# A change to a kernel

A Trainium2 kernel in raw Bass. Each change is traced through the code before it is run; then its result is given, and at the end why.

## The inputs

The reference program's inputs, by name, type and shape:

~~~text
x: float32 [16, 128, 256]
ctx_1024: float32 [16, 128, 256]
L0_xattn_wq: float32 [256, 256]
L0_xattn_bq: float32 [256]
L0_xattn_wk: float32 [256, 256]
L0_xattn_bk: float32 [256]
L0_xattn_wv: float32 [256, 256]
L0_xattn_bv: float32 [256]
L0_ffn_Wg: float32 [256, 8]
L0_ffn_bg: float32 [8]
L0_ffn_W1: float32 [8, 256, 1024]
L0_ffn_b1: float32 [8, 1024]
L0_ffn_W2: float32 [8, 1024, 256]
L0_ffn_b2: float32 [8, 256]
~~~

## The kernel

This version passes the check below. Parts that the changes do not touch are left out, as marked.

~~~python
from contextlib import ExitStack
import concourse.bass as bass
from concourse import mybir
P = 128
ALU = mybir.AluOpType
ACT = mybir.ActivationFunctionType
AX_X = mybir.AxisListType.X
F32 = mybir.dt.float32
F32R = mybir.dt.float32r
F16 = mybir.dt.float16
BF16 = mybir.dt.bfloat16
I32 = mybir.dt.int32
def build_xattn_moe(nc, x, ctx_in, wq, bq, wk, bk, wv, bv, wg, bg, w1, b1, w2, b2, out):
    NB, S, D = x.shape
    NE, _, F = w1.shape
    HEADS = 16
    HD = D // HEADS
    DC = D // P
    FC = F // P
    HC = HEADS // DC
    GH = 4
    NG = HEADS // GH
    VW = 32
    U = 4
    NU = NB // U
    N = NB * S
    TPE = N // P
    ITEM = 2 * P
    ROW = D + NE
    SKIP = 2 * N
    SCALE = 1.0 / HD ** 0.5
    TOPK = 2
    assert S == P and NU >= 2 and NE == 8
    assert HD in (4, 16, 64)
    x_v = x.rearrange("b s d -> s b d")
# ... lines 36 to 39 left out
    table = nc.dram_tensor("token_table", [N, ROW], F32).ap()
    table_v = table.rearrange("(b s) d -> b s d", s=S)
    with ExitStack() as stack:
        def sb(name, shape, dt=F32):
            return stack.enter_context(nc.sbuf_tensor(name, shape, dt))
        def sem(name):
            return stack.enter_context(nc.semaphore(name))
        ident = sb("ident", [P, P])
        head_mask = sb("head_mask", [P, HC])
        earlier = sb("earlier", [P, P], BF16)
# ... lines 50 to 65 left out
        NBR = NE * FC + 2 * DC
# ... lines 67 to 84 left out
        probs = sb("probs", [P, HEADS, P])
        pT = sb("pT", [P, 2, GH, P])
        oT_sb = sb("oT_sb", [P, NG, P])
        inv_sum = sb("inv_sum", [P, HEADS])
        att = sb("att", [P, D])
# ... lines 90 to 94 left out
        xn2 = sb("xn2", [P, D])
        xn2T = sb("xn2T", [P, DC, P])
        lg = sb("lg", [P, U, NE])
        lgs = sb("lgs", [P, U, NE])
# ... lines 99 to 122 left out
        col_f = sb("col_f", [P, TOPK, U])
        hot_s = sb("hot_s", [P, TOPK * U, P], F16)
        hot_c = sb("hot_c", [P, TOPK * U, P], F16)
        ids = sb("ids", [P, NE * TPE])
        ids_f = sb("ids_f", [P, NE * TPE])
        ids_get = sb("ids_get", [P, NE * TPE], I32)
# ... lines 129 to 160 left out
        ps = stack.enter_context(nc.psum_tensor("ps", [P, 8, 512], F32))
        PT, OB, MB = 4, 6, 7
        LG = D
        RK = LG + U * NE
        IDS = 512 - NE * TPE
# ... lines 166 to 190 left out
        exp_s = sem("probs_done")
        pT_ps = sem("pT_in_psum")
        pT_dve = sem("pT_copied_by_dve")
        pT_act = sem("pT_copied_by_act")
        pv_s = sem("pv_in_psum")
        o_sb = sem("oT_in_sbuf")
        o_ps = sem("o_in_psum")
# ... lines 198 to 202 left out
        xn2_out = sem("xn2_stored")
        xn2T_ps = sem("xn2T_in_psum")
        xn2T_sb = sem("xn2T_in_sbuf")
        lg_ps = sem("logits_in_psum")
        lg_read = sem("logits_read")
# ... lines 208 to 211 left out
        pick_s = sem("choices_done")
        rank_read = sem("ranks_read")
        rank_ps = sem("ranks_in_psum")
        hot_s_done = sem("onehots_done")
        ids_ps = sem("ids_in_psum")
        ids_s = sem("ids_added")
        run_s = sem("totals_done")
        cnt_ps = sem("counts_in_psum")
# ... lines 220 to 242 left out
        def wait_alone(eng, signal, value):
            if not isinstance(value, int):
                if eng.engine not in wait_registers:
                    wait_registers[eng.engine] = eng.alloc_register(f"wait_value_{len(wait_registers)}")
                eng.reg_mov(wait_registers[eng.engine], value)
                value = wait_registers[eng.engine]
            eng.wait_ge(consts, 1)
            eng.wait_ge(signal, value)
        def groups(eng, body):
            body(0, False)
            with eng.Fori(1, NU - 1) as q:
                body(q, False)
            body(NU - 1, True)
        @block.sync
        def _(sp):
# ... lines 258 to 269 left out
            def store_cw(q):
                sp.wait_ge(cw_s, q + 1)
                sp.dma_start(table_v[bass.ds(q * U, U), :, D:ROW].rearrange("b s e -> s b e"),
                             cw[:]).then_inc(cw_out, 16)
            def body(q, last):
                for u in range(U):
                    b = q * U + u
                    sp.wait_ge(x1_s, b + 1)
                    sp.dma_start(out_v[bass.ds(b, 1)].rearrange("o s d -> (o s) d"), x1[:]).then_inc(x1_out, 16)
                    sp.wait_ge(xn2_s, b + 1)
                    sp.dma_start(table_v[bass.ds(b, 1), :, 0:D].rearrange("o s d -> (o s) d"),
                                 xn2[:]).then_inc(xn2_out, 16)
                    if not (last and u >= U - 3):
                        sp.wait_ge(xcT_ps, b + 2)
                        sp.dma_start(ctx_sb[(u + 1) % 2][:], ctx_in[bass.ds(b + 3, 1)].rearrange("o s d -> (o s) d")
                                     ).then_inc(ctx_s[(u + 1) % 2], 16)
                    if u == 3 and not (isinstance(q, int) and q == 0):
                        store_cw(q - 1)
            groups(sp, body)
            store_cw(NU - 1)
            sp.wait_ge(x1_out, NB * 16)
            sp.wait_ge(xn2_out, NB * 16)
            sp.wait_ge(cw_out, (NU + 1) * 16)
            sp.wait_ge(gat, 32)
            with sp.Fori(0, NE // 2 - 1) as pair:
# ... lines 295 to 311 left out
        def _(pe):
            def rank_group(q):
                pe.wait_ge(pick_s, q + 1)
                rk = ps[:, PT + 1, RK:RK + U * NE]
                pk = picked[:].rearrange("p u e -> p (u e)")
                pe.matmul(rk, earlier[:], pk, start=True, stop=False)
                for d in range(1, U):
                    pe.matmul(rk[:, d * NE:], ones_bf[:], pk[:, :(U - d) * NE], start=False, stop=False)
                for u in range(U):
                    m = pe.matmul(rk[:, u * NE:(u + 1) * NE], ones_bf[:], run[:], start=False, stop=(u == U - 1))
                m.then_inc(rank_ps, 1)
            def place_ids(q):
                pe.wait_ge(hot_s_done, q + 1)
                for k in range(TOPK * U):
                    m = pe.matmul(ps[:, PT + 1, IDS:512], hot_s[:, k, :], hot_c[:, k, :],
                                  start=(k == 0), stop=(k == TOPK * U - 1))
                m.then_inc(ids_ps, 1)
            def turn_inputs(b, par, loads):
                pe.wait_ge(consts, 1)
                pe.wait_ge(xn_done, b + 1)
                pe.wait_ge(ctx_s[par], loads * 16)
                if isinstance(b, int) and b == 0:
                    pass
                else:
                    pe.wait_ge(v_sb, b)
                for j in range(2 * DC):
                    src = xn if j < DC else ctx_sb[par]
                    m = pe.transpose(ps[:, MB, j * P:(j + 1) * P], src[:, (j % DC) * P:(j % DC + 1) * P], ident[:])
                m.then_inc(xcT_ps, 1)
            def project_qk(b):
                pe.wait_ge(xcT_sb, b + 1)
                if isinstance(b, int) and b == 0:
                    pe.wait_ge(wqk_in, 32)
                for j in range(2 * DC):
                    w = wq_sb if j < DC else wk_sb
                    src = 0 if j < DC else DC
                    for c in range(DC):
                        m = pe.matmul(ps[:, OB, j * P:(j + 1) * P], w[:, c, (j % DC) * P:(j % DC + 1) * P],
                                      xcT[:, src + c, :], start=(c == 0), stop=(c == DC - 1))
                m.then_inc(qk_ps, 1)
            def project_v(b):
                if isinstance(b, int) and b == 0:
                    pe.wait_ge(wv_in, 32)
                for c in range(DC):
                    m = pe.matmul(ps[:, MB, 0:D], xcT[:, DC + c, :], wv_sb[:, c, :],
                                  start=(c == 0), stop=(c == DC - 1))
                m.then_inc(v_ps, 1)
            def scores(b, banks=range(NG)):
                for g in banks:
                    c, first = g * DC // NG, g % (NG // DC) * GH
                    pe.wait_ge(kmask_s, b * DC + c + 1)
                    k_hi, k_lo = (k[:, c, first:first + GH, :] for k in (kmask_hi, kmask_lo))
                    pe.matmul(ps[:, g, :], qk_lo[:, c, :], k_hi, start=True, stop=False)
                    pe.matmul(ps[:, g, :], qk_hi[:, c, :], k_lo, start=False, stop=False)
                    pe.matmul(ps[:, g, :], qk_hi[:, c, :], k_hi, start=False, stop=True).then_inc(s_ps, 1)
            def logits(b, u):
                for c in range(DC):
                    m = pe.matmul(ps[:, PT + 1, LG + u * NE:LG + (u + 1) * NE], xn2T[:, c, :], wg_sb[:, c, :],
                                  start=(c == 0), stop=(c == DC - 1))
                m.then_inc(lg_ps, 1)
            def turn_probs(b, g):
                pe.wait_ge(exp_s, b * NG + g + 1)
                if g >= 2:
                    pe.wait_ge(pT_act if g % 2 else pT_dve, b * (NG // 2) + g // 2)
                elif g == 1 and not (isinstance(b, int) and b == 0):
                    pe.wait_ge(lg_read, b)
                for i in range(GH):
                    m = pe.transpose(ps[:, PT + g % 2, i * P:(i + 1) * P], probs[:, g * GH + i, :], ident[:])
                m.then_inc(pT_ps, 1)
            def times_v(b, g, more1):
                pe.wait_ge(pT_act if g % 2 else pT_dve, b * (NG // 2) + g // 2 + 1)
                if g == 0:
                    pe.wait_ge(v_sb, b + 1)
                    if more1:
                        pe.wait_ge(qk_sb, b + 2)
                for i in range(GH):
                    m = pe.matmul(ps[i * VW:(i + 1) * VW, OB, g * P:(g + 1) * P],
                                  v_ext[:, g * GH + i, :], pT[:, g % 2, i, :], start=True, stop=True,
                                  tile_position=(0, i * VW))
                m.then_inc(pv_s, 1)
            def body(q, last):
                for u in range(U):
                    b = q * U + u
                    more1 = not (last and u >= U - 1)
                    more2 = not (last and u >= U - 2)
                    turn_probs(b, 0)
                    if not (isinstance(q, int) and q == 0 and u == 0):
                        pe.wait_ge(xn2T_sb, b)
                        if u in (1, 3) and not (isinstance(q, int) and q == 0):
                            (rank_group if u == 1 else place_ids)(q - 1)
                        logits(b - 1, (u - 1) % U)
                    if more1:
                        project_v(b + 1)
                    if u in (1, 3) and not (isinstance(q, int) and q == 0):
                        pe.wait_ge(*((rank_read, q) if u == 1 else (ids_s, q + 1)))
                    turn_probs(b, 1)
                    for g in range(NG):
                        times_v(b, g, more1)
                        if g + 2 < NG:
                            turn_probs(b, g + 2)
                    if more1:
                        scores(b + 1, [0])
                    if more2:
                        turn_inputs(b + 2, u % 2, q * (U // 2) + (u // 2 + 2))
                    if more1:
                        scores(b + 1, [1])
                    pe.wait_ge(o_sb, b + 1)
                    for g in range(NG):
                        m = pe.transpose(ps[:, PT, g * P:(g + 1) * P], oT_sb[:, g, :], ident[:])
                    m.then_inc(o_ps, 1)
                    if more2:
                        project_qk(b + 2)
                    if more1:
                        scores(b + 1, range(2, NG))
                    pe.wait_ge(xn2_s, b + 1)
                    for c in range(DC):
                        m = pe.transpose(ps[:, PT + 1, c * P:(c + 1) * P], xn2[:, c * P:(c + 1) * P], ident[:])
                    m.then_inc(xn2T_ps, 1)
            pe.wait_ge(consts, 1)
            pe.wait_ge(small_in, 48)
            pe.transpose(ps[:, PT, 0:NBR], bias_rows[:], ident[0:NBR, 0:NBR]).then_inc(bias_ps, 1)
            turn_inputs(0, 0, 1)
            project_qk(0)
            project_v(0)
            turn_inputs(1, 1, 1)
            scores(0)
            project_qk(1)
            groups(pe, body)
            pe.wait_ge(xn2T_sb, NB)
            logits(NB - 1, U - 1)
            rank_group(NU - 1)
            place_ids(NU - 1)
            pe.wait_ge(run_s, 1)
            pe.matmul(ps[:, PT, 0:NE], ones_bf[:], picks[:], start=True, stop=True).then_inc(cnt_ps, 1)
            g = pe.alloc_register("pe_item")
            pe.reg_mov(g, 1)
            chunks = pe.alloc_register("pe_chunks")
            pe.reg_mov(chunks, 0)
            pairs = pe.alloc_register("pe_pairs")
            pe.reg_mov(pairs, 0)
            def turn_item(k):
                pe.wait_ge(gat, k * 32)
                pe.wait_ge(xt_sb, k)
                for half in range(2):
                    for c in range(DC):
                        m = pe.transpose(ps[:, OB, c * ITEM + half * P:c * ITEM + (half + 1) * P],
                                         rows[half][:, c * P:(c + 1) * P], ident[:])
                m.then_inc(xt_ps, 1)
            pe.wait_ge(lists, 1)
            turn_item(1)
            with pe.Fori(0, NE // 2) as pair:
                for par in range(2):
                    n = pe.value_load(items[0:1, bass.ds(pair * 2 + par, 1)], min_val=2, max_val=N // ITEM)
                    wait_alone(pe, lo1_done, pair * 2 + (par + 1))
                    with pe.Fori(0, n) as _i:
# ... lines 467 to 484 left out
                        for f in range(FC):
                            if f % 2 == 0:
                                pe.wait_ge(h_sb, hp + f // 2 + 3)
                            for half in range(2):
                                y = ps[:, PT + half, 0:D]
                                h_lo_f = hT_lo[:, f, half * P:(half + 1) * P]
                                h_hi_f = hT_hi[:, f, half * P:(half + 1) * P]
# ... lines 492 to 499 left out
        def _(act):
# ... lines 501 to 507 left out
            def copy_xcT(b):
                act.wait_ge(xcT_ps, b + 1)
                act.copy(xcT[:], ps[:, MB, :].rearrange("p (j n) -> p j n", j=2 * DC)).then_inc(xcT_sb, 1)
            def round_weights(par, loads):
                act.wait_ge(w_in[par], loads)
                act.copy(w1_hi[par][:], w1_raw[par][:])
                act.copy(w2_hi[par][:], w2_raw[par][:]).then_inc(hi_done, 1)
            def router_exp(q):
                act.wait_ge(lg_s, q + 1)
                act.activation(ex[:], lgs[:], ACT.Exp).then_inc(ex_s, 1)
            def round_qk(b):
                act.wait_ge(qk_sb, b + 1)
                if not (isinstance(b, int) and b == 0):
                    act.wait_ge(kmask_s, b * DC)
                    act.wait_ge(s_ps, b * NG)
                act.copy(qk_hi[:], qkT[:]).then_inc(qk_hi_s, 1)
            def exp_probs(b, groups_of_heads=range(NG)):
                for g in groups_of_heads:
                    act.wait_ge(max_s, b * NG + g + 1)
                    for h in range(g * GH, (g + 1) * GH):
                        m = act.activation(probs[:, h, :], ps[:, g, (h % GH) * P:(h % GH + 1) * P], ACT.Exp,
                                           bias=negmax[:, h:h + 1])
                    m.then_inc(exp_s, 1)
            def body(q, last):
                for u in range(U):
                    b = q * U + u
                    for g in (1, 3):
                        act.wait_ge(pT_ps, b * NG + g + 1)
                        if g == 3:
                            act.wait_ge(pv_s, b * NG + 2)
                        act.copy(pT[:, 1, :, :], ps[:, PT + 1, :].rearrange("p (i n) -> p i n", i=GH)
                                 ).then_inc(pT_act, 1)
                    act.wait_ge(pv_s, (b + 1) * NG)
                    act.copy(oT_sb[:], ps[:, OB, :].rearrange("p (g n) -> p g n", g=NG)).then_inc(o_sb, 1)
                    if not (last and u >= U - 2):
                        copy_xcT(b + 2)
                    if not (last and u >= U - 1):
                        exp_probs(b + 1, range(NG // 2))
                    if not (last and u >= U - 2):
                        round_qk(b + 2)
                    if not (last and u >= U - 1):
                        exp_probs(b + 1, range(NG // 2, NG))
                    if u == 0 and not (isinstance(q, int) and q == 0):
                        router_exp(q - 1)
                    if last and u == U - 2:
                        round_weights(0, 32)
            act.wait_ge(consts, 1)
            act.activation(act_table[:], minus_half[:, 0:1], ACT.Exp)
            copy_xcT(0)
            round_qk(0)
            copy_xcT(1)
            exp_probs(0)
            round_qk(1)
            groups(act, body)
            router_exp(NU - 1)
            g = act.alloc_register("act_chunks")
            act.reg_mov(g, 0)
            def gelu_item(par):
                k = act.snap(g)
                for f in range(FC):
                    act.wait_ge(h_ps, k + f + 1)
                    if f % 2 == 0:
                        act.wait_ge(h_sb, act.snap(p) + f // 2 + 1)
                    act.activation(h_chunk[:, f % 4, :], ps[:, f % 4, 0:ITEM], ACT.Gelu_apprx_tanh,
                                   bias=bias_now[par][:, f:f + 1]).then_inc(h_act, 1)
                act.reg_add(g, g, FC)
                act.reg_add(p, p, FC // 2)
            def expert(e, pair, par, last):
                n = act.value_load(more_items[0:1, bass.ds(e, 1)], min_val=1, max_val=N // ITEM - 1)
                act.wait_ge(bias_s, e + 1)
                gelu_item(par)
                if not last:
                    round_weights(1 - par, (pair + par + 1) * 32)
                with act.Fori(0, n) as _i:
                    gelu_item(par)
# ... lines 583 to 592 left out
        def _(dve):
            ROUTE_STEPS = 31
            PER_GROUP = 4 * U + ROUTE_STEPS
            FIRST_GROUP = 4 * U + (NU - 2) * (2 * U + 1)
            step = [0]
            base = [0]
            def did(m):
                step[0] += 1
                m.then_inc(dve_step, 1)
            def settle(own=False):
                if own:
                    wait_alone(dve, dve_step, base[0] + step[0])
                else:
                    dve.wait_ge(dve_step, base[0] + step[0])
            def ln1_stats(first, end):
                for b in range(first, end):
                    did(dve.bn_stats(stats[:, b, :], x_all[:, b, :]))
                settle()
                for b in range(first, end):
                    did(dve.bn_aggr(mv[:, b, :], stats[:, b, :]))
                settle()
                did(dve.tensor_copy(mean[:, first:end], mv[:, first:end, 0:1].rearrange("p b o -> p (b o)")))
                dve.tensor_scalar(vare[:, first:end], mv[:, first:end, 1:2].rearrange("p b o -> p (b o)"),
                                  1e-5, None, ALU.add).then_inc(stats_done, 1)
            def normalise(b):
                dve.wait_ge(rstd_done, b // U + 1 if isinstance(b, int) and b < 2 * U else NU)
                if isinstance(b, int) and b == 0:
                    pass
                else:
                    dve.wait_ge(xcT_ps, b)
                dve.tensor_scalar(xn[:], x_all[:, bass.ds(b, 1), :].rearrange("p o d -> p (o d)"),
                                  mean[:, bass.ds(b, 1)], rstd[:, bass.ds(b, 1)],
                                  ALU.subtract, ALU.mult).then_inc(xn_done, 1)
            def copy_qk(b):
                dve.wait_ge(qk_ps, b + 1)
                if not (isinstance(b, int) and b == 0):
                    dve.wait_ge(qk_lo_s, b)
                dve.tensor_tensor(qkT[:], ps[:, OB, :].rearrange("p (j n) -> p j n", j=2 * DC),
                                  bias_cols[:, NE * FC:NBR].unsqueeze(2).to_broadcast([P, 2 * DC, P]),
                                  ALU.add).then_inc(qk_sb, 1)
            def split_qk(b):
                dve.wait_ge(qk_hi_s, b + 1)
                if not (isinstance(b, int) and b == 0):
                    dve.wait_ge(s_ps, b * NG)
                dve.tensor_tensor(qk_lo[:], qkT[:], qk_hi[:].bitcast(F32), ALU.subtract).then_inc(qk_lo_s, 1)
            def copy_v(b):
                dve.wait_ge(v_ps, b + 1)
                if not (isinstance(b, int) and b == 0):
                    dve.wait_ge(pv_s, b * NG)
                dve.tensor_tensor(v_ext[:, :, 0:HD], ps[:, MB, 0:D].rearrange("p (h n) -> p h n", h=HEADS),
                                  bv_bc[:].rearrange("p (h n) -> p h n", h=HEADS), ALU.add).then_inc(v_sb, 1)
            def row_max(b, g):
                dve.wait_ge(s_ps, b * NG + g + 1)
                if g == 0 and not (isinstance(b, int) and b == 0):
                    dve.wait_ge(exp_s, b * NG)
                dve.tensor_reduce(negmax[:, g * GH:(g + 1) * GH],
                                  ps[:, g, :].rearrange("p (h n) -> p h n", h=GH),
                                  AX_X, ALU.max, negate=True).then_inc(max_s, 1)
            def body(q, last):
                step[0] = 0
                base[0] = first_steps + (0 if isinstance(q, int) and q == 0 else
                                         q * PER_GROUP + FIRST_GROUP - PER_GROUP)
                for u in range(U):
                    b = q * U + u
                    more1 = not (last and u >= U - 1)
                    more2 = not (last and u >= U - 2)
                    for g in (0, 2):
                        dve.wait_ge(pT_ps, b * NG + g + 1)
                        if g == 2:
                            dve.wait_ge(pv_s, b * NG + 1)
                        dve.tensor_copy(pT[:, 0, :, :], ps[:, PT, :].rearrange("p (i n) -> p i n", i=GH)
                                        ).then_inc(pT_dve, 1)
                        if g == 0 and not (isinstance(q, int) and q == 0 and u == 0):
                            read_logits(b - 1, (u - 1) % U)
                            if u in (1, 3) and not (isinstance(q, int) and q == 0):
                                (route_ranks if u == 1 else route_add)(q - 1)
                        if g == 0 and more1:
                            split_qk(b + 1)
                        if g == 0 and more2:
                            normalise(b + 2)
                        if not (isinstance(q, int) and q == 0):
                            route(q - 1, u, g // 2)
                    if more1:
                        copy_v(b + 1)
                    if not (isinstance(q, int) and q == 0):
                        route(q - 1, u, 2)
                    if more1:
                        row_max(b + 1, 0)
                        row_max(b + 1, 1)
                    dve.wait_ge(o_ps, b + 1)
                    o_v = ps[:, PT, :].rearrange("p (h w) -> p h w", w=VW)
                    did(dve.reciprocal(inv_sum[:], o_v[:, :, HD:HD + 1].rearrange("p h o -> p (h o)")))
                    settle()
                    did(dve.tensor_tensor(att[:].rearrange("p (h n) -> p h n", h=HEADS), o_v[:, :, 0:HD],
                                          inv_sum[:].unsqueeze(2).to_broadcast([P, HEADS, HD]), ALU.mult))
                    settle()
                    if not (isinstance(q, int) and q == 0 and u == 0):
                        dve.wait_ge(x1_out, b * 16)
                    dve.tensor_tensor(x1[:], att[:], x_all[:, bass.ds(b, 1), :].rearrange("p o d -> p (o d)"),
                                      ALU.add).then_inc(x1_s, 1)
                    dve.wait_ge(x1_s, b + 1)
                    did(dve.bn_stats(stats2[:], x1[:]))
                    settle(own=True)
                    did(dve.bn_aggr(mv2[:], stats2[:]))
                    settle()
                    dve.tensor_scalar(vare2[:], mv2[:, 1:2], 1e-5, None, ALU.add).then_inc(var2_s, 1)
                    if more2:
                        copy_qk(b + 2)
                    dve.wait_ge(rstd2_s, b + 1)
                    if not (isinstance(q, int) and q == 0 and u == 0):
                        dve.wait_ge(xn2_out, b * 16)
                    dve.tensor_scalar(xn2[:], x1[:], mv2[:, 0:1], rstd2[:], ALU.subtract, ALU.mult).then_inc(xn2_s, 1)
                    if more1:
                        row_max(b + 1, 2)
                    dve.wait_ge(xn2T_ps, b + 1)
                    dve.tensor_copy(xn2T[:], ps[:, PT + 1, 0:D].rearrange("p (c n) -> p c n", c=DC)
                                    ).then_inc(xn2T_sb, 1)
                    if more1:
                        row_max(b + 1, 3)
                    if not (isinstance(q, int) and q == 0):
                        route(q - 1, u, 3)
                    elif u + 2 < NU:
                        ln1_stats((u + 2) * U, (u + 3) * U)
            def read_logits(b, u):
                dve.wait_ge(lg_ps, b + 1)
                dve.tensor_tensor(lg[:, u, :], ps[:, PT + 1, LG + u * NE:LG + (u + 1) * NE], bg_bc[:], ALU.add
                                  ).then_inc(lg_read, 1)
            def bc(ap):
                return ap.unsqueeze(2).to_broadcast([P, U, NE])
            def experts(ap):
                return ap.rearrange("p k u -> p (k u)").unsqueeze(2).to_broadcast([P, TOPK * U, NE])
            def flat(ap):
                return ap.rearrange("p k u e -> p (k u) e")
            def route(q, u, place):
                if u == 0:
                    if place == 0:
                        route_shift(q)
                    elif place == 1:
                        first_of_equals(0)
                    elif place == 2:
                        route_mask()
                        second_equals()
                    else:
                        first_of_equals(1)
                        route_pick(q)
                elif u == 1:
                    if place == 0:
                        route_terms(q)
                    elif place == 1:
                        route_places()
                    elif place == 2:
                        route_sums()
                    else:
                        route_split()
                elif u == 2:
                    if place == 0:
                        route_columns()
                        one_hots(q, 0, 0, 2)
                    elif place == 1:
                        one_hots(q, 0, 2, U)
                    elif place == 2:
                        one_hots(q, 1, 0, 2)
                    else:
                        one_hots(q, 1, 2, U).then_inc(hot_s_done, 1)
                else:
                    if place == 0:
                        route_inverse()
                    elif place == 1:
                        route_weights(q)
            def route_shift(q):
                dve.wait_ge(lg_read, (q + 1) * U)
                largest(0, lg)
                dve.tensor_tensor(lgs[:], lg[:], bc(biggest[:, 0, :]), ALU.subtract).then_inc(lg_s, 1)
                did(dve.tensor_tensor(eq[:], lg[:], bc(biggest[:, 0, :]), ALU.is_equal))
            def route_mask():
                did(dve.scalar_tensor_tensor(lgm[:], onehot[:, 0], -1e30, lg[:], ALU.mult, ALU.add))
                settle()
                largest(1, lgm)
            def second_equals():
                did(dve.tensor_tensor(eq[:], lgm[:], bc(biggest[:, 1, :]), ALU.is_equal))
            def route_pick(q):
                dve.wait_ge(rank_ps, q + 1)
                did(dve.tensor_copy(run[:], picks[:]))
                did(dve.tensor_tensor(picked[:], onehot[:, 0], onehot[:, 1], ALU.add))
                settle()
                did(dve.tensor_tensor(pick_sums[:, 0], picked[:, 0], picked[:, 1], ALU.add))
                dve.tensor_tensor(pick_sums[:, 1], picked[:, 2], picked[:, 3], ALU.add).then_inc(pick_s, 1)
                dve.wait_ge(pick_s, q + 1)
            def route_terms(q):
                dve.wait_ge(ex_s, q + 1)
                did(dve.tensor_reduce(ex_sum[:], ex[:], AX_X, ALU.add))
                for k in range(TOPK):
                    did(dve.tensor_tensor(oht[:, k], onehot[:, k], ex[:], ALU.mult))
                settle()
            def route_sums():
                did(dve.tensor_reduce(top[:], oht[:], AX_X, ALU.add))
                did(dve.tensor_tensor(pick_sums[:, 0], pick_sums[:, 0], pick_sums[:, 1], ALU.add))
                settle()
                did(dve.tensor_tensor(picks[:], run[:], pick_sums[:, 0], ALU.add))
                did(dve.tensor_tensor(den[:], top[:, 0, :], top[:, 1, :], ALU.add))
                settle()
            def route_inverse():
                did(dve.scalar_tensor_tensor(den[:], ex_sum[:], 1e-8, den[:], ALU.mult, ALU.add))
                settle()
                did(dve.reciprocal(inv_den[:], den[:]))
                settle()
            def route_ranks(q):
                dve.wait_ge(rank_ps, q + 2)
                rk = ps[:, PT + 1, RK:RK + U * NE].rearrange("p (u e) -> p u e", u=U)
                for k in range(TOPK):
                    m = dve.tensor_tensor(ohr[:, k], onehot[:, k], rk, ALU.mult)
                m.then_inc(rank_read, 1)
                dve.wait_ge(rank_read, q + 1)
            def route_weights(q):
                did(dve.tensor_tensor(wtop[:], top[:], inv_den[:].unsqueeze(1).to_broadcast([P, TOPK, U]), ALU.mult))
                settle()
                did(dve.tensor_tensor(flat(ohw[:]), flat(onehot[:]), experts(wtop[:]), ALU.mult))
                settle()
                dve.wait_ge(cw_out, (q + 1) * 16)
                dve.tensor_tensor(cw[:], ohw[:, 0], ohw[:, 1], ALU.add).then_inc(cw_s, 1)
            def route_places():
                did(dve.tensor_reduce(rank[:], ohr[:], AX_X, ALU.add))
                settle()
                did(dve.tensor_copy(rank_i[:], rank[:]))
                settle()
            def route_split():
                did(dve.tensor_scalar(tile_i[:], rank_i[:], 7, None, ALU.arith_shift_right))
                did(dve.tensor_scalar(slot_i[:], rank_i[:], P - 1, None, ALU.bitwise_and))
                settle()
            def route_columns():
                did(dve.tensor_copy(slot_f[:], slot_i[:]))
                did(dve.scalar_tensor_tensor(col_f[:], code[:], -float(TPE), tile_i[:], ALU.mult, ALU.add))
                settle()
            def largest(k, values):
                did(dve.tensor_reduce(biggest[:, k, :], values[:], AX_X, ALU.max))
                settle()
            def first_of_equals(k):
                settle()
                did(dve.tensor_tensor(eq[:], eq[:], codes[:], ALU.mult))
                settle()
                did(dve.tensor_reduce(code[:, k, :], eq[:], AX_X, ALU.max))
                settle()
                did(dve.tensor_tensor(onehot[:, k], codes[:], bc(code[:, k, :]), ALU.is_equal))
                settle()
            def one_hots(q, k, first, end):
                for u in range(first, end):
                    dve.tensor_scalar(hot_s[:, k * U + u, :], iota_s[:], slot_f[:, k, u:u + 1], None, ALU.is_equal)
                    m = dve.tensor_scalar(hot_c[:, k * U + u, :], iota_c[:], col_f[:, k, u:u + 1],
                                          tok1[:, bass.ds(q * U + u, 1)], ALU.is_equal, ALU.mult)
                return m
            def route_add(q):
                dve.wait_ge(ids_ps, q + 1)
                dve.wait_ge(ids_s, q + 1)
                dve.tensor_tensor(ids[:], ids[:], ps[:, PT + 1, IDS:512], ALU.add).then_inc(ids_s, 1)
            did(dve.memset(v_ext[:], 0.0))
            dve.memset(picks[:], 0.0).then_inc(rank_ps, 1)
            dve.memset(ids[:], 0.0).then_inc(ids_s, 1)
            dve.memset(cw[:], 0.0).then_inc(cw_out, 16)
            dve.memset(cw_next[:], 0.0).then_inc(xt_sb, 1)
            dve.memset(cw_now[:], 0.0).then_inc(y_s, 2)
            dve.memset(h_chunk[:, 0, 0:1], 0.0).then_inc(h_sb, 2)
            settle()
            did(dve.memset(v_ext[:, :, HD:HD + 1], 1.0))
            dve.wait_ge(x_in[0], 16)
            ln1_stats(0, U)
            dve.wait_ge(bias_ps, 1)
            did(dve.tensor_copy(bias_cols[:], ps[:, PT, 0:NBR]))
            dve.wait_ge(consts, 1)
            settle()
            normalise(0)
            normalise(1)
            copy_qk(0)
            split_qk(0)
            dve.wait_ge(bcast_in, 32)
            copy_v(0)
            dve.wait_ge(x_in[1], 16)
            ln1_stats(U, 2 * U)
            for g in range(NG):
                row_max(0, g)
            copy_qk(1)
            first_steps = step[0]
            counts = []
            def counted(q, last):
                body(q, last)
                counts.append(step[0])
            groups(dve, counted)
            assert counts[0] == FIRST_GROUP and counts[1] == PER_GROUP, counts
            last = NU - 1
            read_logits(NB - 1, U - 1)
            route_shift(last)
            first_of_equals(0)
            route_mask()
            second_equals()
            first_of_equals(1)
            route_pick(last)
            route_terms(last)
            route_ranks(last)
            route_places()
            route_split()
            route_columns()
            for k in range(TOPK):
                m = one_hots(last, k, 0, U)
            m.then_inc(hot_s_done, 1)
            route_sums()
            dve.tensor_copy(cnt_f[:], picks[:]).then_inc(run_s, 1)
            route_inverse()
            route_weights(last)
            dve.wait_ge(cnt_ps, 1)
            dve.wait_ge(run_s, 1)
            did(dve.tensor_scalar(cnt_f[:], ps[:, PT, 0:NE], float(ITEM - 1), None, ALU.add))
            settle()
            did(dve.tensor_copy(cnt_i[:], cnt_f[:]))
            settle()
            did(dve.tensor_scalar(cnt_i[:], cnt_i[:], ITEM.bit_length() - 1, None, ALU.arith_shift_right))
            settle()
            did(dve.tensor_scalar(items[:], cnt_i[:], 2.0, None, ALU.max))
            did(dve.tensor_scalar(more_items[:], cnt_i[:], 2.0, -1.0, ALU.max, ALU.add))
            route_add(last)
            dve.wait_ge(ids_s, NU + 1)
            did(dve.tensor_scalar(ids_f[:], ids[:], 0.0, float(SKIP), ALU.is_equal, ALU.mult))
            did(dve.tensor_scalar(ids_get[:], ids[:], -1.0, 0.0, ALU.add, ALU.max))
            settle()
            dve.scalar_tensor_tensor(ids_put[:], ids[:], -1.0, ids_f[:], ALU.add, ALU.add).then_inc(lists, 1)
            g = dve.alloc_register("dve_item")
            dve.reg_mov(g, 1)
            pairs = dve.alloc_register("dve_pairs")
            dve.reg_mov(pairs, 0)
            def take_item(k):
                dve.wait_ge(xt_ps, k)
                for half in range(2):
                    dve.tensor_copy(cw_next[:, half, :], rows[half][:, D:ROW])
                turned = ps[:, OB, :].rearrange("p (c n) -> p c n", c=DC)
                dve.tensor_copy(xT_hi[:], turned).then_inc(xt_hi, 1)
                dve.wait_ge(xt_hi, k)
                dve.tensor_tensor(xT_lo[:], turned, xT_hi[:].bitcast(F32), ALU.subtract).then_inc(xt_sb, 1)
            dve.wait_ge(lists, 1)
            take_item(1)
            def item(e):
# ... lines 931 to 946 left out
                for half in range(2):
                    m = dve.tensor_tensor(yb[:, half, :], ps[:, PT + half, 0:D],
                                          b2_bc[:, bass.ds(e, 1), :].rearrange("p o d -> p (o d)"), ALU.add)
                m.then_inc(y_b, 1)
# ... lines 951 to 958 left out
            def take_bias(e, par):
                dve.tensor_copy(bias_now[par][:], bias_cols[:, bass.ds(e * FC, FC)]).then_inc(bias_s, 1)
            def expert(e, par, first=False, last=False):
                n = dve.value_load(items[0:1, bass.ds(e, 1)], min_val=2, max_val=N // ITEM)
                if not last:
                    take_bias(e + 1, 1 - par)
                if not first:
                    dve.wait_ge(hi_done, e + 1)
                    dve.tensor_tensor(w2_lo[par][:], w2_raw[par][:], w2_hi[par][:].bitcast(F32), ALU.subtract
                                      ).then_inc(lo2_done, 1)
                with dve.Fori(0, n) as _i:
                    item(e)
# ... lines 971 to 978 left out
        def _(pool):
            n = [0]
            def did(m):
                n[0] += 1
                m.then_inc(pool_step, 1)
            def settle():
                pool.wait_ge(pool_step, n[0])
# ... lines 986 to 1008 left out
            def ln1_rstd(part):
                first, end = part * U, (part + 1) * U
                pool.wait_ge(stats_done, part + 1)
                pool.tensor_tensor(rstd[:, first:end], vare[:, first:end], minus_half[:, first:end], ALU.pow
                                   ).then_inc(rstd_done, 1)
            def mask_keys(b):
                for c in range(DC):
                    for part, k, ready in ((kmask_hi, qk_hi, qk_hi_s), (kmask_lo, qk_lo, qk_lo_s)):
                        if c == 0:
                            pool.wait_ge(ready, b + 1)
                        m = pool.tensor_tensor(part[:, c, :, :],
                                               k[:, DC + c:DC + c + 1, :].bitcast(F32).to_broadcast([P, HC, P]),
                                               head_mask[:].unsqueeze(2).to_broadcast([P, HC, P]), ALU.mult)
                    m.then_inc(kmask_s, 1)
            def body(q, last):
                for u in range(U):
                    b = q * U + u
                    pool.wait_ge(var2_s, b + 1)
                    pool.tensor_tensor(rstd2[:], vare2[:], minus_half[:, 0:1], ALU.pow).then_inc(rstd2_s, 1)
                    if not (last and u >= U - 2):
                        pool.wait_ge(s_ps, (b + 2) * NG)
                        mask_keys(b + 2)
                    if isinstance(q, int) and q == 0 and u + 2 < NU:
                        ln1_rstd(u + 2)
            def add_rows():
                for half in range(2):
                    pool.indirect_dma_start(out_rows, bass.IndirectOffsetOnAxis(put_idx[:, half:half + 1], 0),
                                            yw[half][:], None, bounds_check=N - 1, oob_is_err=False,
                                            compute_op=ALU.add).then_inc(put_s, 16)
# ... lines 1038 to 1041 left out
            mask_keys(0)
            pool.wait_ge(s_ps, NG)
            ln1_rstd(1)
            mask_keys(1)
# ... lines 1046 to 1050 left out
            def w1_low_part(par, e):
                wait_alone(pool, hi_done, e + 1)
                pool.tensor_tensor(w1_lo[par][:], w1_raw[par][:], w1_hi[par][:].bitcast(F32), ALU.subtract
                                   ).then_inc(lo1_done, 1)
# ... lines 1055 to 1058 left out
            pool.wait_ge(xn2_out, NB * 16)
            pool.wait_ge(cw_out, (NU + 1) * 16)
            pool.wait_ge(x1_out, NB * 16)
            g = pool.alloc_register("pool_item")
            pool.reg_mov(g, 1)
            def get_rows():
                for half in range(2):
                    pool.indirect_dma_start(rows[half][:], None, table,
                                            bass.IndirectOffsetOnAxis(get_idx[:, half:half + 1], 0)
                                            ).then_inc(gat, 16)
            def put_rows(k, col):
                wait_alone(pool, put_s, k * 32)
                wait_alone(pool, put_q, k * 3)
                pool.tensor_copy(put_idx[:], put_next[:]).then_inc(put_q, 1)
                wait_alone(pool, put_q, k * 3 + 1)
                pool.tensor_copy(put_next[:], put_new[:]).then_inc(put_q, 1)
                wait_alone(pool, put_q, k * 3 + 2)
                pool.tensor_copy(put_new[:], ids_put[:, bass.ds(col, 2)]).then_inc(put_q, 1)
                wait_alone(pool, y_s, k)
                add_rows()
            def item(e, i, par=None):
                k = pool.snap(g)
                col = e * TPE + i * 2
                wait_alone(pool, xt_sb, k)
                pool.tensor_copy(get_idx[:], ids_get[:, bass.ds(col, 2)]).then_inc(idx_s, 1)
                wait_alone(pool, idx_s, k)
                get_rows()
                put_rows(k, col)
                if par is not None:
                    w1_low_part(par, e)
                pool.reg_add(g, g, 1)
            def expert(e, par):
                m = pool.value_load(more_items[0:1, bass.ds(e, 1)], min_val=1, max_val=N // ITEM - 1)
                item(e, 0, par)
                with pool.Fori(0, m) as i:
                    item(e, i + 1)
# ... lines 1095 to 1105 left out
_INS = ["x", "ctx_1024", "L0_xattn_wq", "L0_xattn_bq", "L0_xattn_wk", "L0_xattn_bk", "L0_xattn_wv", "L0_xattn_bv",
        "L0_ffn_Wg", "L0_ffn_bg", "L0_ffn_W1", "L0_ffn_b1", "L0_ffn_W2", "L0_ffn_b2"]
def kernel(**inputs):
# ... lines 1109 to 1114 left out
    for name in _INS:
        a = _np.ascontiguousarray(inputs[name])
        arrays[f"in_{name}"] = a
        args.append(nc.dram_tensor(f"in_{name}", a.shape, _mybir.dt.from_np(a.dtype), kind="ExternalInput").ap())
    shape = arrays["in_x"].shape
    args.append(nc.dram_tensor("out_0", shape, _mybir.dt.float32, kind="ExternalOutput").ap())
# ... lines 1121 to 1124 left out
~~~

## The check

Each version is built for the chip and then run in the instruction-level simulator with its race detector on. The run must end, and the outputs must be finite and agree with the reference within bounds. A version can fail by a data race, a semaphore race, a deadlock, NaN or inf, wrong values, a read of memory that it has not written, or a refusal by the build. The simulator fills memory that was never written with NaN and refuses most reads of bytes that still belong to an earlier tile.

## Change 1, to the kernel above

~~~diff
--- before.py
+++ after.py
@@ -369,17 +369,22 @@
                     m = pe.matmul(ps[:, PT + 1, LG + u * NE:LG + (u + 1) * NE], xn2T[:, c, :], wg_sb[:, c, :],
                                   start=(c == 0), stop=(c == DC - 1))
                 m.then_inc(lg_ps, 1)
+            def pT_copied(b, g):
+                if g == 0:
+                    pe.wait_ge(pT_dve, b + 1)
+                else:
+                    pe.wait_ge(pT_act, b * (NG - 1) + g)
             def turn_probs(b, g):
                 pe.wait_ge(exp_s, b * NG + g + 1)
                 if g >= 2:
-                    pe.wait_ge(pT_act if g % 2 else pT_dve, b * (NG // 2) + g // 2)
+                    pT_copied(b, g - 2)
                 elif g == 1 and not (isinstance(b, int) and b == 0):
                     pe.wait_ge(lg_read, b)
                 for i in range(GH):
                     m = pe.transpose(ps[:, PT + g % 2, i * P:(i + 1) * P], probs[:, g * GH + i, :], ident[:])
                 m.then_inc(pT_ps, 1)
             def times_v(b, g, more1):
-                pe.wait_ge(pT_act if g % 2 else pT_dve, b * (NG // 2) + g // 2 + 1)
+                pT_copied(b, g)
                 if g == 0:
                     pe.wait_ge(v_sb, b + 1)
                     if more1:
@@ -397,13 +402,13 @@
                     turn_probs(b, 0)
                     if not (isinstance(q, int) and q == 0 and u == 0):
                         pe.wait_ge(xn2T_sb, b)
-                        if u in (1, 3) and not (isinstance(q, int) and q == 0):
-                            (rank_group if u == 1 else place_ids)(q - 1)
+                        if u in (0, 2) and not (isinstance(q, int) and q == 0):
+                            (place_ids if u == 0 else rank_group)(q - 1)
                         logits(b - 1, (u - 1) % U)
                     if more1:
                         project_v(b + 1)
-                    if u in (1, 3) and not (isinstance(q, int) and q == 0):
-                        pe.wait_ge(*((rank_read, q) if u == 1 else (ids_s, q + 1)))
+                    if u in (0, 2) and not (isinstance(q, int) and q == 0):
+                        pe.wait_ge(ids_s if u == 0 else rank_read, q)
                     turn_probs(b, 1)
                     for g in range(NG):
                         times_v(b, g, more1)
@@ -438,9 +443,10 @@
             project_qk(1)
             groups(pe, body)
             pe.wait_ge(xn2T_sb, NB)
+            place_ids(NU - 1)
             logits(NB - 1, U - 1)
             rank_group(NU - 1)
-            place_ids(NU - 1)
+            place_ids(NU)
             pe.wait_ge(run_s, 1)
             pe.matmul(ps[:, PT, 0:NE], ones_bf[:], picks[:], start=True, stop=True).then_inc(cnt_ps, 1)
             g = pe.alloc_register("pe_item")
@@ -531,11 +537,11 @@
             def body(q, last):
                 for u in range(U):
                     b = q * U + u
-                    for g in (1, 3):
+                    for g in range(1, NG):
                         act.wait_ge(pT_ps, b * NG + g + 1)
-                        if g == 3:
-                            act.wait_ge(pv_s, b * NG + 2)
-                        act.copy(pT[:, 1, :, :], ps[:, PT + 1, :].rearrange("p (i n) -> p i n", i=GH)
+                        if g >= 2:
+                            act.wait_ge(pv_s, b * NG + g - 1)
+                        act.copy(pT[:, g % 2, :, :], ps[:, PT + g % 2, :].rearrange("p (i n) -> p i n", i=GH)
                                  ).then_inc(pT_act, 1)
                     act.wait_ge(pv_s, (b + 1) * NG)
                     act.copy(oT_sb[:], ps[:, OB, :].rearrange("p (g n) -> p g n", g=NG)).then_inc(o_sb, 1)
@@ -545,6 +551,8 @@
                         exp_probs(b + 1, range(NG // 2))
                     if not (last and u >= U - 2):
                         round_qk(b + 2)
+                    act.wait_ge(xn2T_ps, b + 1)
+                    act.copy(xn2T[:], ps[:, PT + 1, 0:D].rearrange("p (c n) -> p c n", c=DC)).then_inc(xn2T_sb, 1)
                     if not (last and u >= U - 1):
                         exp_probs(b + 1, range(NG // 2, NG))
                     if u == 0 and not (isinstance(q, int) and q == 0):
@@ -656,22 +664,20 @@
                     b = q * U + u
                     more1 = not (last and u >= U - 1)
                     more2 = not (last and u >= U - 2)
-                    for g in (0, 2):
-                        dve.wait_ge(pT_ps, b * NG + g + 1)
-                        if g == 2:
-                            dve.wait_ge(pv_s, b * NG + 1)
-                        dve.tensor_copy(pT[:, 0, :, :], ps[:, PT, :].rearrange("p (i n) -> p i n", i=GH)
-                                        ).then_inc(pT_dve, 1)
-                        if g == 0 and not (isinstance(q, int) and q == 0 and u == 0):
-                            read_logits(b - 1, (u - 1) % U)
-                            if u in (1, 3) and not (isinstance(q, int) and q == 0):
-                                (route_ranks if u == 1 else route_add)(q - 1)
-                        if g == 0 and more1:
-                            split_qk(b + 1)
-                        if g == 0 and more2:
-                            normalise(b + 2)
-                        if not (isinstance(q, int) and q == 0):
-                            route(q - 1, u, g // 2)
+                    dve.wait_ge(pT_ps, b * NG + 1)
+                    dve.tensor_copy(pT[:, 0, :, :], ps[:, PT, :].rearrange("p (i n) -> p i n", i=GH)
+                                    ).then_inc(pT_dve, 1)
+                    if not (isinstance(q, int) and q == 0 and u == 0):
+                        read_logits(b - 1, (u - 1) % U)
+                    if u in (0, 2) and not (isinstance(q, int) and q == 0):
+                        (route_add if u == 0 else route_ranks)(q - 1)
+                    if more1:
+                        split_qk(b + 1)
+                    if more2:
+                        normalise(b + 2)
+                    if not (isinstance(q, int) and q == 0):
+                        route(q - 1, u, 0)
+                        route(q - 1, u, 1)
                     if more1:
                         copy_v(b + 1)
                     if not (isinstance(q, int) and q == 0):
@@ -704,10 +710,6 @@
                     dve.tensor_scalar(xn2[:], x1[:], mv2[:, 0:1], rstd2[:], ALU.subtract, ALU.mult).then_inc(xn2_s, 1)
                     if more1:
                         row_max(b + 1, 2)
-                    dve.wait_ge(xn2T_ps, b + 1)
-                    dve.tensor_copy(xn2T[:], ps[:, PT + 1, 0:D].rearrange("p (c n) -> p c n", c=DC)
-                                    ).then_inc(xn2T_sb, 1)
-                    if more1:
                         row_max(b + 1, 3)
                     if not (isinstance(q, int) and q == 0):
                         route(q - 1, u, 3)
@@ -734,31 +736,32 @@
                         second_equals()
                     else:
                         first_of_equals(1)
-                        route_pick(q)
                 elif u == 1:
                     if place == 0:
+                        route_pick(q)
+                    elif place == 1:
                         route_terms(q)
-                    elif place == 1:
-                        route_places()
                     elif place == 2:
                         route_sums()
                     else:
-                        route_split()
+                        route_inverse()
                 elif u == 2:
                     if place == 0:
+                        route_places()
+                    elif place == 1:
+                        route_split()
+                    elif place == 2:
                         route_columns()
-                        one_hots(q, 0, 0, 2)
-                    elif place == 1:
-                        one_hots(q, 0, 2, U)
-                    elif place == 2:
-                        one_hots(q, 1, 0, 2)
                     else:
-                        one_hots(q, 1, 2, U).then_inc(hot_s_done, 1)
+                        route_weights(q)
                 else:
                     if place == 0:
-                        route_inverse()
+                        one_hots(q, 0, 0, 3)
                     elif place == 1:
-                        route_weights(q)
+                        one_hots(q, 0, 3, U)
+                        one_hots(q, 1, 0, 2)
+                    elif place == 2:
+                        one_hots(q, 1, 2, U).then_inc(hot_s_done, 1)
             def route_shift(q):
                 dve.wait_ge(lg_read, (q + 1) * U)
                 largest(0, lg)
@@ -842,11 +845,14 @@
                 return m
             def route_add(q):
                 dve.wait_ge(ids_ps, q + 1)
-                dve.wait_ge(ids_s, q + 1)
+                if not (isinstance(q, int) and q == 0):
+                    dve.wait_ge(ids_s, q)
                 dve.tensor_tensor(ids[:], ids[:], ps[:, PT + 1, IDS:512], ALU.add).then_inc(ids_s, 1)
             did(dve.memset(v_ext[:], 0.0))
             dve.memset(picks[:], 0.0).then_inc(rank_ps, 1)
-            dve.memset(ids[:], 0.0).then_inc(ids_s, 1)
+            did(dve.memset(ids[:], 0.0))
+            did(dve.memset(hot_s[:], 0.0))
+            dve.memset(hot_c[:], 0.0).then_inc(hot_s_done, 1)
             dve.memset(cw[:], 0.0).then_inc(cw_out, 16)
             dve.memset(cw_next[:], 0.0).then_inc(xt_sb, 1)
             dve.memset(cw_now[:], 0.0).then_inc(y_s, 2)
@@ -879,6 +885,7 @@
             assert counts[0] == FIRST_GROUP and counts[1] == PER_GROUP, counts
             last = NU - 1
             read_logits(NB - 1, U - 1)
+            route_add(last)
             route_shift(last)
             first_of_equals(0)
             route_mask()
@@ -907,7 +914,7 @@
             settle()
             did(dve.tensor_scalar(items[:], cnt_i[:], 2.0, None, ALU.max))
             did(dve.tensor_scalar(more_items[:], cnt_i[:], 2.0, -1.0, ALU.max, ALU.add))
-            route_add(last)
+            route_add(NU)
             dve.wait_ge(ids_s, NU + 1)
             did(dve.tensor_scalar(ids_f[:], ids[:], 0.0, float(SKIP), ALU.is_equal, ALU.mult))
             did(dve.tensor_scalar(ids_get[:], ids[:], -1.0, 0.0, ALU.add, ALU.max))
~~~

### Trace

1. The hunks in order.
   - PE: new `pT_copied`, with thresholds `pT_dve` b+1 and `pT_act` 3b+g.
   - PE: `place_ids` moves from u=3 to u=0 and `rank_group` from u=1 to u=2 (bank PT+1), with their waits on `ids_s` and `rank_read`.
   - PE tail: `place_ids(NU - 1)` before the last logits and `place_ids(NU)` at the end.
   - ACT: copies g=1,2,3 into `pT[:, g % 2]` from banks 4/5, and takes over the `xn2T` copy.
   - DVE: keeps g=0 only, moves `route_add` and `route_ranks`, loses the `xn2T_ps` wait.
   - DVE `route`: new placement over u and place.
   - DVE `route_add`: new `ids_s` threshold. Prologue: memsets of `hot_s` and `hot_c`. Tail: two adds.

2. `pT` thresholds. ACT increments `pT_act` three times per b. For b=0 the values after g=1,2,3 are 1,2,3, and `b * (NG - 1) + g` gives 1,2,3. For b=5, g=2 it asks 17 = 15+2. `pT_dve` is b+1. Each semaphore has one producer, so the counts match.

3. `pT` slots. Does ACT g=2 overwrite slot 0 while `times_v(b,0)` reads it? It waits `pv_s` at `b * NG + g - 1` = 4b+1, the end of that read. For g=3 it waits 4b+2. For g=1, slot 1 was last read by `times_v(b-1,3)`, and ACT already passed `act.wait_ge(pv_s, (b + 1) * NG)` in the previous turn. DVE g=0 waits `pT_ps` 4b+1, issued by PE after all of `times_v(b-1, ...)`; the Trainium skill's tensor engine page says MATMULs start and complete in program order. Slot 0 is safe across the engine change.

4. Banks 4 and 5. `turn_probs(b,2)` refills bank 4 after `pT_dve` b+1, so DVE has left it before ACT reads it. The o transposes overwrite bank 4 after `times_v(b,2)` waited `pT_act` 3b+2. DVE reads bank 4 again only after `o_ps`. For bank 5, `turn_probs(b,1)` waits `lg_read` b, and at u=0 or u=2 `ids_s` q or `rank_read` q, so DVE has finished before ACT's g=1 copy. The ACT `xn2T` copy waits `xn2T_ps` b+1; PE next writes bank 5 only past `xn2T_sb` b+1, and DVE reads it only after `lg_ps`. No two engines meet in one bank.

5. The removed DVE wait on `xn2T_ps`. Could DVE write `xn2` for b+1 while PE still transposes `xn2` for b? In turn b+1 DVE first waits `pT_ps` 4(b+1)+1, which completes after those transposes, and the DMA side has `xn2_out`. The `xn2T` buffer itself: ACT rewrites it after `xn2T_ps` b+1, issued behind `logits(b-1)`, its last reader. The removed g=2 waits leave `copy_v` its own `pv_s` (b+1)*NG. The question closes.

6. Does ACT deadlock at the new wait? In turn b it comes before `exp_probs(b+1, 2..3)`. PE reaches `xn2T_ps` after `project_qk(b+2)` (needs `xcT_sb`, already copied by ACT), `scores(b+1, 2..3)` (needs `kmask_s`; those banks' exp was awaited by `turn_probs`) and `xn2_s` b+1. DVE reaches `xn2` after `copy_qk(b+2)`, `rstd2_s` and `xn2_out` b*16. Pool reaches rstd2 after `mask_keys(b+1)`, fed by `split_qk(b+1)` early in the same DVE turn. `round_qk(b+2)` on ACT needs `s_ps` 4(b+2) and `kmask_s` (b+2)*DC, both upstream. None needs the late exps. At the last turn the ACT copy is unconditional and gives the NBth `xn2T_sb`. No cycle.

7. Id counts. The prologue sets `hot_s_done` to 1 over zeroed `hot_s` and `hot_c`. Body q=1: `place_ids(0)` waits 1 and adds zeros, `ids_ps` becomes 1, `route_add(0)` waits 1, `ids_s` becomes 1, and PE waits `ids_s` 1. u=3 of body 1 makes `hot_s_done` 2. Body 2: `place_ids(1)` waits 2 and places group 0. After body NU-1: `hot_s_done` = NU, `ids_s` = NU-1. Tail: `place_ids(NU - 1)` waits NU; `route_add(last)` waits `ids_ps` NU and `ids_s` NU-1; then `place_ids(NU)` waits NU+1 and `route_add(NU)` waits `ids_ps` NU+1 and `ids_s` NU. The final `dve.wait_ge(ids_s, NU + 1)` meets 1+...: NU-1 plus 2 = NU+1. All groups are added once.

8. Memset visibility. `ids` and `hot_s` are counted by `did` and covered by the `settle()` that follows; `first_steps = step[0]` includes both. `hot_c` carries the signal, and DVE's strict FIFO puts the `hot_s` memset before it. If the first `route_add` gets int 0 it skips the wait, which the settle covers. In the loop q-1=0 gives a wait for 0, harmless.

9. Reuse of the one-hots. DVE writes them at u=3 of body q; PE reads at u=0 of body q+1; the next write at u=3 follows `route_add`'s `ids_ps` wait. In the tail, `route_add(last)` precedes the tail's `one_hots`, so `place_ids(NU - 1)` has finished.

10. Ranks. `rank_ps` starts at 1. Body q, u=1: `route_pick(q-1)` waits q, met by `rank_group(q-2)` of the previous body (or the memset), so `run` and `picked` are free; `pick_s` becomes q. At u=2 PE waits `pick_s` q, `rank_ps` becomes q+1, `route_ranks(q-1)` waits q+1 and PE waits `rank_read` q. Tail: `pick_s` NU, `rank_ps` NU+1, `rank_read` NU. Does `route_sums` at u=1 alter what PE reads at u=2? It writes `picks` and `pick_sums`, while PE reads `run` and `picked`. Correct values remain.

11. Route dependencies on DVE. u=1: pick, terms (`ex_s` q comes from ACT's u=0), sums, then inverse on settled `den` and `ex_sum`. u=2: `route_ranks` waits its own `rank_read`, then places, split, columns, each ending in `settle()`; then weights on settled `inv_den` and `top`. u=3: one-hots on settled `slot_f` and `col_f`; ranges (0:3, 3:4) and (0:2, 2:4) cover all eight. `onehot` and `code` are rewritten only in the next u=0. `cw_out` q*16 at u=2 comes from the memset plus `store_cw` up to q-2, issued in the previous body; SP takes the new `cw` at u=3.

12. Counter assertion. Route steps: shift 2, first_of_equals 6, mask 2, second 1, pick 3, terms 3, places 2, sums 4, split 2, columns 2, inverse 2, weights 2, in all 31. The four per-turn steps stay. `PER_GROUP` and `FIRST_GROUP` hold.

13. Tail bank 5. PE writes ids, then logits; DVE reads logits after `lg_ps`, then ids. The logits' `start=True` clears bits over the bank, not data, by the Trainium skill's PSUM page, and ids are complete by then. `rank_group` waits `pick_s` NU, sent after both reads; `place_ids(NU)` waits for one-hots that follow `route_ranks(last)`. Closed.

14. Weighing. New operands are legal: ACT reads PSUM and writes fp32 SBUF, and DVE memsets fp16 SBUF. The riskiest new access is ACT's copy of `xn2T` out of bank 5, closed by `xn2T_ps` b+1 before it and PE's `xn2T_sb` wait after it. The delayed id pipeline has matching totals. No fault is found; the forecast is a pass, with residual risk in the many shifted counts.

Verdict before the run: it passes the check (chance of passing: 88 in 100).

### Result

The version passed the check.

## Why change 1 passed

A near version failed with a data race:

~~~text
PsumBankConflict: PSUM bank conflict (core 0): DVE READ(ps) and the earlier PE WRITE(ps) both use PSUM bank 5, partitions 0-31, and nothing orders them: the earlier instruction is PE instruction #1113 and engine DVE is only synchronized with PE instructions through #1105.
Prior Instruction I-1583 :  PE Matmult out=[dt.float32@ps_set+2944:[[4096, 128], [1, 128]]] in=[dt.float16@hot_c_set+896:[[1024, 128], [1, 128]], dt.float16@hot_s_set+896:[[1024, 128], [1, 128]]] start_tensor_calc=False stop_tensor_calc=True tile_size=(128, 128) tile_position=(0, 0)  update:S[ids_in_psum]++1
[cut]
~~~

From that version to this one (the hunks that bear on the fault; 6 others are left out):

~~~diff
--- before.py
+++ after.py
@@ -439,6 +444,6 @@
             groups(pe, body)
             pe.wait_ge(xn2T_sb, NB)
+            place_ids(NU - 1)
             logits(NB - 1, U - 1)
-            place_ids(NU - 1)
             rank_group(NU - 1)
             place_ids(NU)
~~~

The riskiest spot is the PE tail, where the group's one-hot matmuls and the last logits share PSUM bank 5 (`PT + 1`). In the passing version `place_ids(NU - 1)` stands before `logits(NB - 1, U - 1)`. `lg_ps` is incremented by the last logits matmul, so DVE's `dve.wait_ge(lg_ps, b + 1)` in `read_logits` also covers the id matmuls. PE next writes the bank in `rank_group`, behind `pick_s` NU. DVE sends that in `route_pick(last)`, after both `read_logits` and `route_add(last)`.

In the near version the logits came first. `place_ids` needed only `hot_s_done` NU, already reached in the last body, so it wrote columns `IDS:512` while DVE read the logits.

The message fits. The PE write is #1113, updates `ids_in_psum` and uses `hot_c`/`hot_s` at offset 896 = 7·128, the eighth of eight matmuls. DVE is synchronized through #1105, eight earlier, which is the logits signal. The DVE read is likely `read_logits`, since the message names only DVE READ(ps).

The rule is that two engines may not use one bank and quadrant unordered, even in disjoint columns. The message enforces it and the Trainium skill's PSUM page states it. MATMULs completing in program order is from its tensor engine page.

On a chip. No chip run of this version is shown, and a pass in the simulator leaves that open.

The trace in hindsight. Step 13 decided it: "PE writes ids, then logits; DVE reads logits after `lg_ps`, then ids", with `rank_group` held by `pick_s` NU "sent after both reads". That is the order the near version lacked.

Recounted: `pT_act` 3b+g, `ids_s` NU-1 plus 2 = NU+1, `hot_s_done` NU after the bodies, and 31 route steps. All agree with the code. 

Step 14 ranked the `xn2T` copy as riskiest, while the near run broke in the tail. Nothing rested on left-out lines. The pass settles, for the simulator, the residual doubt over the "many shifted counts" and the new ACT wait of step 6.

To carry over. When matmul groups that share a PSUM bank and quadrant are reordered, check which is the latest matmul whose semaphore the reader has waited on, and that every PE write to that bank and quadrant is either issued before it or held until the read is done, in the tail as well as in the loop.
